# A change to a kernel

A Trainium2 kernel in raw Bass. Each change is traced through the code before it is run; then its result is given, and at the end why.

## The inputs

From the reference program:

~~~python
kernel_name = 'mk_gps_d1_gnn_r8_e2eb9b'
~~~

The reference program's inputs, by name, type and shape:

~~~text
x: float32 [6250, 256]
src: int32 [106250]
dst: int32 [106250]
edge_attr_64: float32 [106250, 64]
L0_gnn_u: float32 [64, 128]
L0_gnn_W1: float32 [448, 512]
L0_gnn_b1: float32 [512]
L0_gnn_W2: float32 [512, 256]
L0_gnn_b2: float32 [256]
L0_mix_Wq: float32 [4, 256, 256]
L0_mix_Wk: float32 [4, 256, 256]
L0_mix_Wv: float32 [4, 256, 256]
L0_mix_Wo: float32 [4, 256, 256]
L0_mix_bo: float32 [4, 256]
L0_mix_ln1_g: float32 [4, 256]
L0_mix_ln1_b: float32 [4, 256]
L0_mix_W1: float32 [4, 256, 1024]
L0_mix_b1: float32 [4, 1024]
L0_mix_W2: float32 [4, 1024, 256]
L0_mix_b2: float32 [4, 256]
L0_mix_ln2_g: float32 [4, 256]
L0_mix_ln2_b: float32 [4, 256]
L0_ffn_router_w: float32 [32, 256]
L0_ffn_router_b: float32 [32]
L0_ffn_W1: float32 [32, 256, 64]
L0_ffn_b1: float32 [32, 64]
L0_ffn_W2: float32 [32, 64, 256]
L0_ffn_b2: float32 [32, 256]
~~~

## The kernel

This version passes the check below. Parts that the changes do not touch are left out, as marked.

~~~python
from contextlib import ExitStack
import concourse.bass as bass
from concourse import mybir
F32 = mybir.dt.float32
F32R = mybir.dt.float32r
I32 = mybir.dt.int32
U16 = mybir.dt.uint16
BF16 = mybir.dt.bfloat16
U32 = mybir.dt.uint32
ALU = mybir.AluOpType
ACT = mybir.ActivationFunctionType
AX = mybir.AxisListType.X
P = 125
TILES = 50
D = 256
KC = D // 128
# ... lines 17 to 19 left out
GT = PAIR * P
# ... lines 21 to 33 left out
ESEGS = ETILES + TILES - 1
CH = 17
CHUNKS = ECOL // CH
GH = 512
GHC = GH // 128
GLOB = 128
EXP = 32
EXP_PART = 4
IDLE_SCATTER = 48
IDLE_SEGMENT = 1
EH = 64
YROW = D + 4
# ... lines 46 to 52 stand in the diff
RSQRT_MAGIC = float(0x5f3759df)
RND = 8388608.0
ROWS_LN = LAYERS * KC
NROW = 4 * ROWS_LN + LAYERS * FC + GHC + 1
NCONST = 10 + 128 // DH
SCALE = DH ** -0.25
SORT_AT = (2, 15)
SPARE = ETILES * SEG - EDGES
SPARE_P = SPARE // 2
XPIECE = 25
BLOCK_FIRST = (0, 4, 8, 12, 16, 20, 23)
BLOCK_LAST = (3, 7, 11, 15, 19, 22, 24)
# ... lines 65 to 84 left out
def build(nc, x, src, edge_attr, u, gW1, gb1, gW2, gb2, Wq, Wk, Wv, Wo, bo, ln1_g, ln1_b, mW1, mb1, mW2, mb2,
# ... lines 86 to 88 left out
    queries = [nc.dram_tensor(f"queries{i}", (N, D), F32, kind="Internal").ap() for i in range(2)]
    x_rows = x.rearrange("(p t) d -> p t d", t=TILES)
    query_rows = [q.rearrange("(p t) d -> p t d", t=TILES) for q in queries]
    edge_rows = edge_attr.rearrange("(p c) a -> p c a", c=ECOL)
    ctx = ExitStack()
    with ctx:
        def sb(name, shape, dt=F32, where=None):
            return (where or ctx).enter_context(nc.sbuf_tensor(name, shape, dt))
        def both(name, shape, where=None):
            return [sb(f"{name}_{n}", shape, F32R, where) for n in ("hi", "lo")]
        bank = [ctx.enter_context(nc.psum_tensor(f"bank{i}", [128, 512], F32)) for i in range(8)]
        PT, PQ, PQT, PM, PH0, PH1, PY, PS = bank
# ... lines 101 to 107 stand in the diff
        tri = sb("tri", [128, 128])
        cols = sb("cols", [128, NROW])
        iota_node = sb("iota_node", [128, P])
        iota_seg = sb("iota_seg", [128, ESEGS])
        iota_part = sb("iota_part", [128, 1])
        ekind = sb("ekind", [128, ESEGS])
        ekind_i = sb("ekind_i", [1, ESEGS], I32)
        efirst_i = sb("efirst_i", [1, ESEGS], I32)
        segtmp = sb("segtmp", [1, ESEGS])
        xst = sb("xst", [P, TILES, 2])
        cnt = sb("cnt", [P, TILES])
        tot = sb("tot", [P, TILES])
# ... lines 120 to 145 left out
        h2 = sb("h2", [128, KC, GT], F32, layers)
# ... lines 147 to 177 left out
        w1 = both("w1", [128, KC, FF], layers)
        w2 = both("w2", [128, FC, D], layers)
        graph_raw = ExitStack()
        raw_g1 = sb("raw_g1", [128, 3, GH], F32, graph_raw)
        raw_gu = sb("raw_gu", [128, GH], F32, graph_raw)
# ... lines 183 to 197 left out
        h1 = both("h1", [128, KC, GT], layers)
        qT = sb("qT", [128, KC, GT], F32, layers)
        qin = sb("qin", [P, PAIR, D], F32, layers)
        hid = [sb(f"hid{i}", [128, 2, GT], F32, layers) for i in range(2)]
        hidh = [both(f"hidh{i}", [128, 2, GT], layers) for i in range(2)]
# ... lines 203 to 220 left out
        g1 = both("g1", [128, 3, GH], gnn)
        g2 = both("g2", [128, GHC, D], gnn)
        gnn.close()
        experts = ExitStack()
        fmask = sb("fmask", [P, TILES, EXP], F32, experts)
        fprod = sb("fprod", [P, TILES, EXP], F32, experts)
        fpos = sb("fpos", [P, TILES], F32, experts)
        fpos_i = sb("fpos_i", [P, TILES], I32, experts)
        fexp = sb("fexp", [P, TILES], F32, experts)
        fkind = sb("fkind", [128, FSEGS], F32, experts)
        fkind_i = sb("fkind_i", [1, FSEGS], I32, experts)
# ... lines 232 to 240 stand in the diff
        experts.close()
        weights_place = sb("weights_place", [128, 2 * (3 * GH + GHC * D) + 2 * PAIR * D + TILES * (2 * EA + 2) - PAIR * D])
# ... lines 243 to 249 stand in the diff
        g1col = sb("g1col", [128, GHC])
        tail_half = sb("tail_half", [P, PAIR])
        asum = sb("asum", [P, PAIR, EA])
        an = sb("an", [P, PAIR, 2 * EA])
        crec = sb("crec", [P, 2, PAIR, 1])
        gbn = sb("gbn", [P, PAIR, 6])
        gmv = sb("gmv", [P, PAIR, 2])
        gve = sb("gve", [P, PAIR])
        logit = sb("logit", [P, PAIR, EXP])
        best = sb("best", [P, PAIR, 8])
        besti = sb("besti", [P, PAIR, 8], U32)
        chosen = sb("chosen", [P, PAIR, EXP])
        before_j = sb("before_j", [P, 2, PAIR, EXP])
        rank_j = sb("rank_j", [P, PAIR, EXP])
# ... lines 264 to 270 stand in the diff
        xn = staged[:, 0:PAIR * D].rearrange("p (j d) -> p j d", j=PAIR)
        rw_in = staged[0:EXP, PAIR * D:PAIR * D + D]
        fb1_r = staged[0:EXP, PAIR * D + D:PAIR * D + D + EH]
        def sems(names):
            return [ctx.enter_context(nc.semaphore(n)) for n in names.split()]
        src_loaded, rows_loaded, w_mix, w_1, w_2, w_b2 = sems("src_loaded rows_loaded w_mix w_1 w_2 w_b2")
        X_LOADED = [ctx.enter_context(nc.semaphore(f"x_loaded{i}")) for i in range(TILES // XPIECE)]
        gw_raw, gw_hi, gw_lo, rw_raw, f_w, attr0, attr1 = sems("gw_raw gw_hi gw_lo rw_raw f_w attr0 attr1")
        consts, cols_T, cols_ready = sems("consts cols_T cols_ready")
        v_step, p_step = sems("v_step p_step")
        r_cnt, sort_pe = sems("r_cnt sort_pe")
# ... lines 282 to 299 left out
        gcol_pe, gcol_ready, n_in0, n_in1, n_xn, n_an, n_T = sems("gcol_pe gcol_ready n_in0 n_in1 n_xn n_an n_T")
        n_hi, n_lo, n_H, n_relu, n_hhi, n_hlo, n_Y, n_x, n_y = sems("n_hi n_lo n_H n_relu n_hhi n_hlo n_Y n_x n_y")
        n_ve, n_root, n_sh = sems("n_ve n_root n_sh")
        n_z, n_zT, n_zTs, n_log, n_top, rw_T, rw_ready = sems("n_z n_zT n_zTs n_log n_top rw_T rw_ready")
        F_IN = [ctx.enter_context(nc.semaphore(f"f_in{i}")) for i in range(YIN)]
        f_bias, f_ones, f_scat, f_z = sems("f_bias f_ones f_scat f_z")
        f_T, f_zT, f_w1, f_h, f_hTs, f_o = sems("f_T f_zT f_w1 f_h f_hTs f_o")
# ... lines 307 to 309 left out
        def mm(o, left, right, start, stop):
            return nc.tensor.matmul(o, left, right, start=start, stop=stop, skip_group_check=True)
        def mm3(o, left, right, start, stop):
            (lh, ll), (rh, rl) = left, right
            mm(o, lh, rh, start, False)
            mm(o, lh, rl, False, False)
            return mm(o, ll, rh, False, stop)
# ... lines 317 to 322 left out
        def at(halves, *where):
            return [h[where] for h in halves]
# ... lines 325 to 327 left out
        def segments(eng, depth, body):
            def step(q, r, live):
                body(live, lambda d: (YIN * q + (r - d), (r - d) % YIN, q if r >= d else q - 1,
                                      (r - d) % OUTS, YIN // OUTS * q + (r - d) // OUTS))
            for r in range(YIN):
                step(0, r, lambda d, r=r: d <= r)
            with eng.Fori(1, FSEGS // YIN) as q:
                for r in range(YIN):
                    step(q, r, lambda d: True)
            for r in range(depth):
                step(FSEGS // YIN, r, lambda d, r=r: d > r)
# ... lines 339 to 378 left out
        def chunks(b, k=KC, n=GT):
            return b[:, 0:k * n].rearrange("p (k n) -> p k n", k=k)
        def pair(t, g, n=D):
            return t[:, bass.ds(g * PAIR, PAIR), 0:n]
# ... lines 383 to 386 left out
        def f32(ap):
            return ap.bitcast(F32)
        def seg_turns(t):
            return range(SEG_STEP * t, SEG_STEP * (t + 1)) if 0 <= t < GROUPS else ()
        def load_segment(eng, n):
            first = eng.value_load(efirst_i[0:1, n:n + 1], min_val=0, max_val=(ETILES - 1) * SEG)
# ... lines 393 to 395 left out
            eng.dma_start(rows_in[n % RIN][:, :, :],
                          edges_sorted[bass.ds(first, SEG), :].rearrange("(p r) c -> p r c", r=SEGR)).then_inc(S_IN[n % RIN], 16)
# ... lines 398 to 409 left out
        def _(sp):
            sp.dma_start(src_i[:, :], src.rearrange("(p c) -> p c", c=ECOL)).then_inc(src_loaded, 16)
            for i in range(TILES // XPIECE):
                w = slice(i * XPIECE, (i + 1) * XPIECE)
# ... lines 414 to 521 left out
            def load_experts(part):
                if part == 0:
                    sp.dma_start(fw2[EH:EH + 1, :], fb2.rearrange("(a e) h -> a (e h)", a=1)).then_inc(f_w, 16)
                e = slice(part * EXP_PART, (part + 1) * EXP_PART)
                for k in range(KC):
                    sp.dma_start(fw1[:, k, part * EXP_PART * EH:(part + 1) * EXP_PART * EH].rearrange("p (e h) -> p e h", h=EH),
                                 fW1[e, k * 128:(k + 1) * 128, :].rearrange("e p h -> p e h")).then_inc(f_w, 16)
                sp.dma_start(fw2[0:EH, part * EXP_PART * D:(part + 1) * EXP_PART * D].rearrange("p (e h) -> p e h", h=D),
# ... lines 530 to 538 left out
            for n in range(FSEGS):
                first = sp.value_load(ffirst_i[0:1, n:n + 1], min_val=0, max_val=N - P)
                if n >= YIN:
                    sp.wait_ge(f_row, n - YIN + 1)
                    sp.wait_ge(f_idx, 2 * (n - YIN + 1))
                sp.dma_start(yin[n % YIN][:, :], tokens_sorted[bass.ds(first, P), :]).then_inc(F_IN[n % YIN], 16)
        @block_.gpsimd
        def _(pool):
            nc.gpsimd.memset(ones[:, :], 1.0).then_inc(consts, 1)
# ... lines 548 to 554 left out
            nc.gpsimd.affine_select(out=ident[:, :], in_=ones[:, :], compare_op=ALU.is_equal, fill=0.0,
                                    base=0, pattern=[[-1, 128]], channel_multiplier=1).then_inc(consts, 1)
            nc.gpsimd.affine_select(out=tri[:, :], in_=ones[:, :], compare_op=ALU.is_gt, fill=0.0,
# ... lines 558 to 583 left out
            def scatter(span):
                for i in range(*span):
# ... lines 586 to 593 left out
                    nc.gpsimd.indirect_dma_start(
                        out=edges_sorted, out_offset=bass.IndirectOffsetOnAxis(ap=pos_i[:, i:i + 1], axis=0),
                        in_=stage[:, slot, j, :], in_offset=None).then_inc(SCATTERED[slot], 16)
            def seg_low(n):
# ... lines 598 to 604 left out
                nc.gpsimd.tensor_tensor(kb[:, n % 4, :], rows_in[n % RIN][:, :, EA], ekind[:, n:n + 1].to_broadcast((128, SEGR)),
                                        ALU.subtract).then_inc(s_kb, 1)
# ... lines 607 to 609 left out
                nc.gpsimd.tensor_tensor(ehl[n % 4][:, :, EA + 2:2 * EA + 2], rows_in[n % RIN][:, :, 0:EA],
                                        f32(ehl[n % 4][:, :, 0:EA]), ALU.subtract).then_inc(s_lo, 1)
# ... lines 612 to 650 left out
            for t in range(TILES):
                nc.gpsimd.indirect_dma_start(
                    out=tokens_sorted, out_offset=bass.IndirectOffsetOnAxis(ap=fpos_i[:, t:t + 1], axis=0),
# ... lines 654 to 657 left out
            for n in range(FSEGS):
                pool.wait_ge(f_row, n + 1)
                pool.wait_ge(f_idx, 2 * n + 2)
                nc.gpsimd.indirect_dma_start(
                    out=out, out_offset=bass.IndirectOffsetOnAxis(ap=oidx[n % OUTS][:, :], axis=0),
                    in_=orow[n % OUTS][:, :], in_offset=None, bounds_check=N - 1, oob_is_err=False).then_inc(F_OUT[n % OUTS], 16)
            for slot in range(OUTS):
                pool.wait_ge(F_OUT[slot], 16 * (FSEGS // OUTS))
        @block_.scalar
        def _(act):
# ... lines 668 to 671 left out
            nc.scalar.copy(cols[:, :], PS[:, 0:NROW]).then_inc(cols_ready, 1)
# ... lines 673 to 679 left out
            def gelu(l, g, c):
# ... lines 681 to 686 left out
                for j in range(2):
                    a = nc.scalar.activation(hid[c % 2][:, j, :], chunks(PH[c % 2])[:, j, :], ACT.Gelu,
# ... lines 689 to 693 left out
                nc.scalar.copy(hidh[c % 2][0][:, :, :], hid[c % 2][:, :, :]).then_inc(f_hi, 1)
            def copy_queries(l, g):
# ... lines 696 to 699 left out
                nc.scalar.copy(qT[:, :, :], chunks(PQT)).then_inc(q_copied, 1)
            def attention_high(l, g):
# ... lines 702 to 705 left out
                nc.scalar.copy(h1[0][:, :, :], chunks(PT)).then_inc(a_hi, 1)
            def key_affine(l, g):
# ... lines 708 to 712 left out
                for k in range(KC):
                    a = ident_act(h2[:, k, :], chunks(PT)[:, k, :], scale=gcol(LN1_G, l, k), bias=gcol(LN1_B, l, k))
                a.then_inc(k_h, 1)
            def copy_keys(l, g):
# ... lines 717 to 720 left out
                nc.scalar.copy(kr[m % KR][:, :, :], paired(PK)).then_inc(k_copied, 1)
# ... lines 722 to 728 left out
            def copy_max(l, b):
                act.wait_ge(m_bc, block(l, b) + 1)
                act.wait_ge(g_sub, nth(l, BLOCK_FIRST[b]))
                nc.scalar.copy(mbc[:, :], PK[0:P, D:2 * D]).then_inc(m_copied, 1)
# ... lines 733 to 743 left out
            def down_high(l):
# ... lines 745 to 747 left out
                nc.scalar.copy(w2[0][:, :, :], raw[:, :].rearrange("p (k n) -> p k n", k=FC)).then_inc(w2_hi, 1)
            def warm_gelu():
                nc.scalar.activation(gelu_warm[:, 1:2], gelu_warm[:, 0:1], ACT.Gelu)
            def seg_hi(n):
# ... lines 752 to 757 left out
                nc.scalar.copy(ehl[n % 4][:, :, 0:EA], rows_in[n % RIN][:, :, 0:EA]).then_inc(s_hi, 1)
# ... lines 759 to 832 left out
            nc.scalar.copy(g1[0][:, 0:2, :], raw_g1[:, 0:2, :]).then_inc(gw_hi, 1)
            nc.scalar.copy(g1[0][:, 2, :], raw_g1[:, 2, :]).then_inc(gw_hi, 1)
# ... lines 835 to 841 left out
            def graph_high(g):
                act.wait_ge(n_T, g + 1)
                act.wait_ge(n_H, 2 * g)
                nc.scalar.copy(cT[0][:, 0:2, :], chunks(PT)).then_inc(n_hi, 1)
                nc.scalar.copy(cT[0][:, 2, :], PS[:, 0:GT]).then_inc(n_hi, 1)
            def graph_relu(g, c):
                act.wait_ge(n_H, 2 * g + c + 1)
                if g:
                    act.wait_ge(n_hlo, 2 * (g - 1) + c + 1)
                for j in range(2):
                    a = nc.scalar.activation(ghid[c][:, j, :], chunks(PH[c])[:, j, :], ACT.Relu,
                                             bias=g1col[:, 2 * c + j:2 * c + j + 1])
# ... lines 854 to 862 stand in the diff
                for j in range(PAIR):
                    row = res[:, PAIR * g + j, :]
                    a = ident_act(zt[:, j, :], row[:, 0:D], scale=row[:, D:D + 1], bias=row[:, D + 1:D + 2])
                a.then_inc(n_z, 1)
            def route_copy(g):
                act.wait_ge(n_zT, g + 1)
                act.wait_ge(n_log, g)
                nc.scalar.copy(zT[:, :, :], chunks(PQ)).then_inc(n_zTs, 1)
            graph_input(0)
            nc.scalar.copy(g2[0][:, :, :], raw_g2[:, :, :]).then_inc(gw_hi, 1)
            act.wait_ge(rw_T, 1)
            nc.scalar.copy(rwT[:, :, :], chunks(PQ, KC, EXP)).then_inc(rw_ready, 1)
            nc.scalar.copy(fb1T[:, :], PQ[0:EH, KC * EXP:(KC + 1) * EXP]).then_inc(rw_ready, 1)
            for i in range(1, GROUPS + 6):
# ... lines 877 to 879 left out
                    graph_relu(i - 2, 0)
                if live(5):
                    route_copy(i - 5)
                if live(2):
                    graph_hidden_high(i - 2, 0)
                    graph_relu(i - 2, 1)
                if live(1):
                    graph_high(i - 1)
                if live(2):
                    graph_hidden_high(i - 2, 1)
                if live(0):
# ... lines 891 to 917 stand in the diff
            def moments(st, t):
                nc.vector.bn_stats(st[:, t, :], res_row(t)).then_inc(v_step, 1)
                steps[0] += 1
            steps = [0]
            def step_(instruction):
                instruction.then_inc(v_step, 1)
                steps[0] += 1
            def stepped():
                dve.wait_ge(v_step, steps[0])
            def variance(st, w):
                two_mean, half_diff, m2, diff2, var_sum, var = (w[:, r, :] for r in range(6))
                stepped()
                step_(nc.vector.tensor_tensor(two_mean, st[:, :, 1], st[:, :, 4], ALU.add))
                step_(nc.vector.tensor_tensor(half_diff, st[:, :, 1], st[:, :, 4], ALU.subtract))
# ... lines 932 to 957 left out
            def segment_tables(nk, width, segs, kind, kind_int, first_int, turn, o):
# ... lines 959 to 972 left out
                nc.vector.tensor_tensor(segtmp[:, 0:segs], iota_seg[0:1, 0:segs], kind[0:1, 0:segs], ALU.subtract).then_inc(sort_dve, 1)
# ... lines 974 to 976 left out
            def kind_mask(i):
                if i >= KINDS + MASKS:
                    dve.wait_ge(e_acc, 2 * (i - KINDS - MASKS + 1))
                elif i >= MASKS:
                    dve.wait_ge(e_rank, i - MASKS + 1)
                nc.vector.tensor_scalar(kmask[i % MASKS][:, :], kind16[:, :], float(i % KINDS), None, ALU.is_equal).then_inc(e_mask, 1)
            def kind_place(b):
                for h in range(2):
                    part = slice(h * HALF, (h + 1) * HALF)
# ... lines 986 to 988 left out
            def first_ranks():
                one = ones[0:BOTH, 0:1].to_broadcast((BOTH, HALF))
                dve.wait_ge(sort_pe, 1)
                nc.vector.tensor_tensor_scan(first_rank[:, 0:HALF], one, PH0[0:BOTH, 0:HALF], 0.0, ALU.mult, ALU.add).then_inc(sort_dve, 1)
                dve.wait_ge(e_rank, KINDS)
                dve.wait_ge(sort_dve, 1)
                nc.vector.tensor_tensor_scan(first_rank[:, HALF:ECOL], one, PH1[0:BOTH, 0:HALF], first_rank[:, HALF - 1:HALF],
# ... lines 996 to 999 left out
                for h in range(2):
                    part = slice(h * HALF, (h + 1) * HALF)
                    nc.vector.tensor_tensor(first_rank[:, part], first_rank[:, part], PH[h][0:BOTH, 0:HALF], ALU.subtract).then_inc(sort_dve, 1)
                dve.wait_ge(sort_dve, 5)
                dve.wait_ge(sort_pe, 2)
                step_(nc.vector.tensor_copy(kcol[0:UPPER, 4:5], PY[0:UPPER, 130:131]))
                step_(nc.vector.tensor_scalar(kcol[UPPER:BOTH, 4:5], PY[UPPER:BOTH, 130:131], -float(EDGES), None, ALU.add))
# ... lines 1007 to 1014 left out
                nc.vector.tensor_tensor(column[UPPER:BOTH, :], first_rank[UPPER:BOTH, :], scr[1][UPPER:BOTH, :], ALU.subtract).then_inc(sort_dve, 1)
            dve.wait_ge(consts, NCONST)
            nc.vector.tensor_copy(tri16[:, :], tri[:, :]).then_inc(e_mask, 1)
            nc.vector.tensor_tensor(row16[:, :], ident[0:BOTH, 0:KINDS], ident[0:BOTH, UPPER:BOTH], ALU.add).then_inc(e_mask, 1)
# ... lines 1019 to 1068 left out
            def normalise(o, g, mv, r):
                for j in range(PAIR):
                    a = nc.vector.tensor_scalar(o[:, j, :], res_row(PAIR * g + j), mv[:, j, 0:1], r[:, j:j + 1], ALU.subtract, ALU.mult)
# ... lines 1072 to 1085 left out
            def attention_low(l, g):
                dve.wait_ge(a_hi, nth(l, g) + 1)
                nc.vector.tensor_tensor(h1[1][:, :, :], chunks(PT), f32(h1[0][:, :, :]), ALU.subtract).then_inc(a_lo, 1)
# ... lines 1089 to 1097 left out
            def hidden_low(l, g, c):
                dve.wait_ge(f_hi, 4 * nth(l, g) + c + 1)
                nc.vector.tensor_tensor(hidh[c % 2][1][:, :, :], hid[c % 2][:, :, :], f32(hidh[c % 2][0][:, :, :]),
                                        ALU.subtract).then_inc(f_lo, 1)
            def forward_residual(l, g):
# ... lines 1103 to 1105 left out
                nc.vector.tensor_tensor(pair(res, g), pair(res, g), paired(PY), ALU.add).then_inc(f_res, 1)
# ... lines 1107 to 1132 left out
            def block_max(l, b):
# ... lines 1134 to 1140 left out
                if b == 0:
                    step_(nc.vector.tensor_reduce(now, chunks(PK, KC, P), AX, ALU.max))
                    stepped()
                else:
                    before = mrun[:, 1 - b % 2, :]
                    step_(nc.vector.tensor_reduce(mnew[:, :], chunks(PK, KC, P), AX, ALU.max))
# ... lines 1147 to 1151 left out
                for k in range(KC):
                    a = nc.vector.tensor_scalar(dg[:, k, :], ident[:, :], now[:, k:k + 1], None, ALU.mult)
                a.then_inc(m_diag, 1)
                if b > 0:
                    if n > 1:
                        dve.wait_ge(m_scale, (BLOCKS - 1) * l + b - 1)
                    nc.vector.tensor_tensor(fd[:, :], before, now, ALU.subtract).then_inc(m_fall, 1)
            def subtract_max(l, g):
# ... lines 1160 to 1164 left out
                nc.vector.tensor_tensor(ek[m % 2][:, :, :], kr[m % KR][:, :, :], mbc[:, :].unsqueeze(1).to_broadcast((P, PAIR, D)),
                                        ALU.subtract).then_inc(g_sub, 1)
# ... lines 1167 to 1169 left out
            def add_block(l, b):
# ... lines 1171 to 1173 left out
                if b == 0:
                    nc.vector.tensor_copy(esacc[:, :], PQT[:, 500:504:2])
                    nc.vector.tensor_copy(acc[:, :, :], chunks(PG, KC, D)).then_inc(g_acc, 1)
# ... lines 1177 to 1180 left out
                for k in range(KC):
                    f = fexp_k[:, b % 2, k:k + 1]
                    nc.vector.scalar_tensor_tensor(out=esacc[:, k:k + 1], in0=esacc[:, k:k + 1], scalar=f,
                                                   in1=PQT[:, 500 + 2 * k:501 + 2 * k], op0=ALU.mult, op1=ALU.add)
                for k in range(KC):
                    f = fexp_k[:, b % 2, k:k + 1]
                    a = nc.vector.scalar_tensor_tensor(out=acc[:, k, :], in0=acc[:, k, :], scalar=f, in1=chunks(o, KC, D)[:, k, :],
# ... lines 1188 to 1190 left out
            def softmax_queries(l, g):
# ... lines 1192 to 1198 left out
                nc.vector.tensor_tensor(qd[:, :, :].rearrange(heads, d=DH), q3,
                                        qstat[:, 0, :].unsqueeze(2).to_broadcast((P, PAIR * HEADS, DH)),
                                        ALU.subtract).then_inc(s_sub, 1)
# ... lines 1202 to 1213 left out
            def up_low(l, k):
                if k == 0:
                    dve.wait_ge(w1_hi, l + 1)
                a = nc.vector.scalar_tensor_tensor(out=w1[1][:, k, :], in0=raw[:, k * FF:(k + 1) * FF], scalar=gcol(LN2_G, l, k),
                                                   in1=f32(w1[0][:, k, :]), op0=ALU.mult, op1=ALU.subtract)
                if k == KC - 1:
                    a.then_inc(w1_lo, 1)
            def up_bias(l):
# ... lines 1222 to 1225 left out
                nc.vector.tensor_tensor(b1p[:, :], PH0[:, 0:2 * FC:2], cols[:, r:r + FC], ALU.add).then_inc(b1_ready, 1)
            def down_low(l):
                dve.wait_ge(w2_hi, l + 1)
                nc.vector.tensor_tensor(w2[1][:, :, :], raw[:, :].rearrange("p (k n) -> p k n", k=FC), f32(w2[0][:, :, :]),
                                        ALU.subtract).then_inc(w2_lo, 1)
            def context(l):
# ... lines 1232 to 1238 left out
                for k in range(KC):
                    a = nc.vector.tensor_scalar(gn[:, k, :], chunks(PT, KC, D)[:, k, :], gcol(LN1_G, l, k), gcol(LN1_B, l, k),
# ... lines 1241 to 1245 left out
                nc.vector.tensor_tensor(ct[:, :, :], chunks(PH1, KC, 128), blockmask[:, :].unsqueeze(1).to_broadcast((128, KC, 128)),
# ... lines 1247 to 1250 left out
                nc.vector.scalar_tensor_tensor(out=mmat[:, :, :], in0=bo_b[:, :].unsqueeze(1).to_broadcast((128, KC, D)),
                                               scalar=1.0 / HEADS, in1=chunks(PY, KC, D), op0=ALU.mult, op1=ALU.add).then_inc(c_ready, 1)
            def seg_tiles(n, count):
                _, tiles = nc.values_load_multi_w_load_instructions(
                    ekind_i[0:1, n:n + count], engines=[mybir.EngineType.DVE], min_val=0, max_val=TILES - 1)
                return tiles
            def seg_add(n, tile):
                o = agg[:, bass.ds(tile, 1), :].rearrange("p a c -> p (a c)")
# ... lines 1259 to 1287 left out
            def key_step(t):
# ... lines 1289 to 1304 left out
                if t == TABLES_AT:
                    segment_tables(KINDS, SEG, ESEGS, ekind, ekind_i, efirst_i, 0, PY)
# ... lines 1307 to 1401 left out
            nc.vector.tensor_tensor(g1[1][:, 0:2, :], raw_g1[:, 0:2, :], f32(g1[0][:, 0:2, :]), ALU.subtract).then_inc(gw_lo, 1)
            nc.vector.tensor_tensor(g1[1][:, 2, :], raw_g1[:, 2, :], f32(g1[0][:, 2, :]), ALU.subtract).then_inc(gw_lo, 1)
            dve.wait_ge(gcol_pe, 1)
            nc.vector.tensor_tensor(g1col[:, :], PM[:, 0:2 * GHC:2], cols[:, NROW - 1 - GHC:NROW - 1], ALU.add).then_inc(gcol_ready, 1)
# ... lines 1406 to 1412 left out
                stepped()
                step_(nc.vector.reciprocal(crec[:, 1, :, :], crec[:, 0, :, :]))
            def graph_means(g):
                stepped()
                dve.wait_ge(n_T, g)
                twice = (P, PAIR, 2, EA)
                nc.vector.tensor_tensor(an[:, :, :].rearrange("p j (r a) -> p j r a", r=2), asum[:, :, :].unsqueeze(2).to_broadcast(twice),
                                        crec[:, 1, :, :].unsqueeze(3).to_broadcast(twice), ALU.mult).then_inc(n_an, 1)
            def graph_low(g):
                dve.wait_ge(n_hi, 2 * g + 2)
                nc.vector.tensor_tensor(cT[1][:, 0:2, :], chunks(PT), f32(cT[0][:, 0:2, :]), ALU.subtract).then_inc(n_lo, 1)
# ... lines 1424 to 1430 stand in the diff
                nc.vector.tensor_tensor(pair(res, g), pair(res, g), paired(PY), ALU.add).then_inc(n_y, 1)
                dve.wait_ge(n_y, g + 1)
                if g:
                    dve.wait_ge(n_sh, g)
                stepped()
                for j in range(PAIR):
                    step_(nc.vector.bn_stats(gbn[:, j, :], res_row(PAIR * g + j)))
                stepped()
                for j in range(PAIR):
                    step_(nc.vector.bn_aggr(gmv[:, j, :], gbn[:, j, :]))
                stepped()
# ... lines 1442 to 1446 left out
            def route_logits(g):
# ... lines 1448 to 1450 left out
                nc.vector.tensor_tensor(logit[:, :, :], PM[0:P, 0:PAIR * EXP].rearrange("p (j e) -> p j e", j=PAIR),
# ... lines 1452 to 1482 left out
            nc.vector.tensor_tensor(g2[1][:, :, :], raw_g2[:, :, :], f32(g2[0][:, :, :]), ALU.subtract).then_inc(gw_lo, 1)
# ... lines 1484 to 1516 left out
            nc.vector.tensor_copy(tot[:, 0:EXP], PS[0:P, 64:64 + EXP]).then_inc(sort_dve, 1)
            dve.wait_ge(sort_dve, SORT_AT[1] + 1)
            nc.vector.tensor_tensor_scan(totinc[:, 0:EXP], ones[0:P, 0:EXP], tot[:, 0:EXP], 0.0, ALU.mult, ALU.add).then_inc(sort_dve, 1)
            dve.wait_ge(sort_dve, SORT_AT[1] + 2)
            nc.vector.tensor_tensor(base[:, 0:EXP], totinc[:, 0:EXP], tot[:, 0:EXP], ALU.subtract).then_inc(sort_dve, 1)
            dve.wait_ge(sort_dve, SORT_AT[1] + 3)
            nc.vector.tensor_tensor(base[:, 0:EXP], base[:, 0:EXP], PS[0:P, 0:EXP], ALU.add).then_inc(sort_dve, 1)
            nc.vector.tensor_copy(kcol[0:EXP, 0:1], PS[0:EXP, 128:129]).then_inc(sort_dve, 1)
            dve.wait_ge(sort_dve, SORT_AT[1] + 4)
            stepped()
            step_(nc.vector.tensor_tensor(fprod[:, :, :], fmask[:, :, :], by_tile(base[:, 0:EXP]), ALU.mult))
            stepped()
            step_(nc.vector.tensor_reduce(fpos[:, :], fprod[:, :, :], AX, ALU.add))
# ... lines 1530 to 1546 stand in the diff
                    nc.vector.tensor_scalar(omiss[:, :], y[:, D + 3:D + 4], fkind[0:P, n:n + 1], float(4 * N),
                                            ALU.not_equal, ALU.mult).then_inc(f_idx, 1)
                    dve.wait_ge(f_idx, 2 * n + 1)
                    dve.wait_ge(F_OUT[n % OUTS], 16 * (n // OUTS))
                    nc.vector.tensor_tensor(oidx[n % OUTS][:, :], omiss[:, :], y[:, D + 2:D + 3], ALU.add).then_inc(f_idx, 1)
                    dve.wait_ge(f_o, n + 1)
                    nc.vector.scalar_tensor_tensor(out=orow[n % OUTS][:, :], in0=O_BANK[n % 3][0:P, 0:D], scalar=0.0, in1=y[:, 0:D],
                                                   op0=ALU.max, op1=ALU.add).then_inc(f_row, 1)
        @block_.tensor
        def _(pe):
            def transposes(o, i, n, k=KC):
                for j in range(PAIR):
                    for c in range(k):
                        a = nc.tensor.transpose(o[0:128, c, j * n:(j + 1) * n], i[:, j, c * 128:(c + 1) * 128], ident[0:n, 0:n])
                return a
            pe.wait_ge(consts, NCONST)
            def count_edges(k):
                pe.wait_ge(e_mask, SELECTORS + k + 1)
                for h in range(2):
                    a = mm(PH[h][0:BOTH, 0:HALF], count16[0:P, KINDS - 1 - k:KINDS - 1 - k + BOTH],
# ... lines 1567 to 1570 left out
            def edge_starts():
                pe.wait_ge(sort_dve, 5)
                mm(PY[0:BOTH, 130:131], tri[0:BOTH, 0:BOTH], kcol[:, 0:1], True, True).then_inc(sort_pe, 1)
            def edge_table():
                pe.wait_ge(sort_dve, SORT_AT[0] + 10)
                mm(PY[:, 0:ESEGS], ones[0:KINDS, :], cmp[0:KINDS, 0:ESEGS], True, True).then_inc(sort_pe, 1)
            def rank_edges(b):
# ... lines 1578 to 1580 left out
                for h in range(2):
                    part = slice(h * HALF, (h + 1) * HALF)
                    if b:
                        pe.wait_ge(e_acc, 2 * (b - 1) + h + 1)
                    mm(PH[h][0:P, 0:HALF], tri16[0:P, 0:P], kmask[(KINDS + b) % MASKS][:, part], True, False)
                    mm(PH[h][0:P, 0:HALF], row16[:, b:b + 1].to_broadcast((BOTH, P)), column[:, part], False, True).then_inc(e_rank, 1)
            def transpose_queries(l, g):
# ... lines 1588 to 1592 left out
                transposes(chunks(PQT), qin, P).then_inc(q_T, 1)
            def attend(l, g):
# ... lines 1595 to 1600 left out
                for j in range(PAIR):
                    for k in range(KC):
                        a = mm(PMQ[0:P, j * D:(j + 1) * D], qT[:, k, j * P:(j + 1) * P], mmat[:, k, :], k == 0, k == KC - 1)
                a.then_inc(a_prod, 1)
            def attention_transpose(l, g):
# ... lines 1606 to 1610 left out
                transposes(chunks(PT), xh1, P).then_inc(a_xT, 1)
            def up(l, g, c):
# ... lines 1613 to 1620 left out
                for m in range(2):
                    for k in range(KC):
                        a = mm3(chunks(PH[c % 2])[:, m, :], at(w1, slice(None), k, slice((2 * c + m) * 128, (2 * c + m + 1) * 128)),
                                at(h1, slice(None), k, slice(None)), k == 0, k == KC - 1)
                a.then_inc(f_up, 1)
            def down(l, g, c):
# ... lines 1627 to 1633 left out
                for m in range(2):
                    for j in range(PAIR):
                        a = mm3(PY[0:P, j * D:(j + 1) * D], at(hidh[c % 2], slice(None), m, slice(j * P, (j + 1) * P)),
                                at(w2, slice(None), 2 * c + m, slice(None)),
                                c == 0 and m == 0 and j == 0, c == FC // 2 - 1 and m == 1)
                a.then_inc(f_dn, 1)
            def key_transpose(l, g):
# ... lines 1641 to 1646 left out
                transposes(chunks(PT), xh2[m % XR], P).then_inc(k_xT, 1)
            def keys(l, g):
# ... lines 1649 to 1656 left out
                for j in range(PAIR):
                    for k in range(KC):
                        a = mm(PK[0:P, j * D:(j + 1) * D], h2[:, k, j * P:(j + 1) * P], wqk[:, k, 0:D], k == 0, k == KC - 1)
                a.then_inc(k_prod, 1)
            def queries_of(l, g):
# ... lines 1662 to 1666 left out
                for j in range(PAIR):
                    for k in range(KC):
                        a = mm(PMQ[0:P, j * D:(j + 1) * D], h2[:, k, j * P:(j + 1) * P], wqk[:, k, D:2 * D], k == 0, k == KC - 1)
                a.then_inc(s_prod, 1)
            def max_transpose(l, b):
                pe.wait_ge(m_pair, block(l, b) + 1)
                for k in range(KC):
                    a = nc.tensor.transpose(PK[:, k * P:(k + 1) * P], km[:, k * 128:(k + 1) * 128], ident[0:P, 0:P])
                a.then_inc(m_T, 1)
            def max_broadcast(l, b):
                pe.wait_ge(m_diag, block(l, b) + 1)
                mm(PK[0:P, D:2 * D], ones[:, 0:P], dg[:, :, :].rearrange("p k n -> p (k n)"), True, True).then_inc(m_bc, 1)
            def weigh(l, g):
# ... lines 1680 to 1685 left out
                elif first_of_block(g) and block(l, b):
                    pe.wait_ge(g_acc, block(l, b))
                for j in range(PAIR):
                    for h in range(KC):
                        a = mm(o[:, h * D:(h + 1) * D], ek[m % 2][:, j, h * 128:(h + 1) * 128], xh2[m % XR][:, j, :],
                               first_of_block(g) and j == 0 and h == 0, False)
                a.then_inc(g_prod, 1)
            def sum_transpose(l, b, after):
# ... lines 1694 to 1698 left out
                for h in range(KC):
                    for j in range(PAIR):
                        a = mm(PQT[:, 500 + 2 * h:502 + 2 * h], es[:, j, h * 128:(h + 1) * 128], ones[0:P, 0:2], j == 0, j == PAIR - 1)
                a.then_inc(g_sumT, 1)
            def up_bias(l, part):
# ... lines 1704 to 1708 left out
                for c in part:
                    for k in range(KC):
                        a = mm(PH0[:, 2 * c:2 * c + 1], raw[:, k * FF + c * 128:k * FF + (c + 1) * 128], gcol(LN2_B, l, k), k == 0, k == KC - 1)
                a.then_inc(b1_pe, 1)
            def context(l):
                pe.wait_ge(c_scaled, l + 1)
                for h in range(KC):
                    for k in range(KC):
                        a = nc.tensor.transpose(PT[:, k * D + h * 128:k * D + (h + 1) * 128], acc[:, h, k * 128:(k + 1) * 128], ident[:, :])
# ... lines 1718 to 1721 left out
                for h in range(KC):
                    for k in range(KC):
                        a = mm(PH1[:, h * 128:(h + 1) * 128], raw_vo[:, 0, k, h * 128:(h + 1) * 128],
# ... lines 1725 to 1728 left out
                for h in range(KC):
                    a = mm(PY[:, h * D:(h + 1) * D], ct[:, h, :], raw_vo[:, 1, h, :], True, True)
                a.then_inc(c_out, 1)
            def segment(n):
# ... lines 1733 to 1738 left out
                for j in range(SEGR):
                    a = mm(SEG_BANK[n % 2][0:P, 0:2 * EA + 2], oh[n % 4][:, j, :], ehl[n % 4][:, j, :], j == 0, j == SEGR - 1)
# ... lines 1741 to 1847 left out
            nc.tensor.transpose(PS[:, 0:NROW], colrows[:, :], ident[0:NROW, 0:NROW]).then_inc(cols_T, 1)
# ... lines 1849 to 1851 left out
            def graph_transpose(g):
# ... lines 1853 to 1855 left out
                transposes(chunks(PT), xn, P)
                for j in range(PAIR):
                    a = nc.tensor.transpose(PS[:, j * P:(j + 1) * P], an[:, j, :], ident[0:P, 0:P])
                a.then_inc(n_T, 1)
            def graph_up(g, c):
                pe.wait_ge(n_lo, 2 * g + 2)
                if g == 0:
                    pe.wait_ge(gw_lo, 2)
# ... lines 1864 to 1866 left out
                for m in range(2):
                    hc = slice((2 * c + m) * 128, (2 * c + m + 1) * 128)
                    for k in range(KC):
                        mm3(chunks(PH[c])[:, m, :], at(g1, slice(None), k, hc), at(cT, slice(None), k, slice(None)), k == 0, False)
                    for half in range(2):
                        a = mm(chunks(PH[c])[:, m, :], g1[half][:, 2, hc], cT[0][:, 2, :], False, half == 1)
                a.then_inc(n_H, 1)
            def graph_down(g, c):
                if g == 0:
                    pe.wait_ge(gw_lo, 3)
                if c == 0:
                    pe.wait_ge(n_y, g)
# ... lines 1879 to 1885 stand in the diff
                pe.wait_ge(n_z, g + 1)
                pe.wait_ge(n_zTs, g)
                pe.wait_ge(rw_ready, 2)
                transposes(chunks(PQ), zt, P).then_inc(n_zT, 1)
            def route_logits(g):
                pe.wait_ge(n_zTs, g + 1)
                pe.wait_ge(n_top, g)
                for j in range(PAIR):
                    for k in range(KC):
                        a = mm(PM[0:P, j * EXP:(j + 1) * EXP], zT[:, k, j * P:(j + 1) * P], rwT[:, k, :], k == 0, k == KC - 1)
                a.then_inc(n_log, 1)
            pe.wait_ge(s_add, ESEGS)
            pe.wait_ge(gw_raw, 80)
            for c in range(GHC):
                a = mm(PM[:, 2 * c:2 * c + 1], raw_gu[:, c * 128:(c + 1) * 128], cols[:, NROW - 1:NROW], True, True)
            a.then_inc(gcol_pe, 1)
            graph_transpose(0)
            pe.wait_ge(rw_raw, 48)
            for k in range(KC):
                nc.tensor.transpose(PQ[:, k * EXP:(k + 1) * EXP], rw_in[:, k * 128:(k + 1) * 128], ident[0:EXP, 0:EXP])
            nc.tensor.transpose(PQ[0:EH, KC * EXP:(KC + 1) * EXP], fb1_r, ident[0:EXP, 0:EXP]).then_inc(rw_T, 1)
# ... lines 1907 to 1917 left out
                if live(1):
                    graph_transpose(i - 1)
                if live(3):
                    graph_down(i - 3, 0)
                    graph_down(i - 3, 1)
            pe.wait_ge(r_cnt, 1)
            mm(PS[0:P, 0:EXP], tri[0:P, 0:P], cnt[:, 0:EXP], True, True)
            mm(PS[0:P, 64:64 + EXP], ones[0:P, 0:P], cnt[:, 0:EXP], True, True)
            mm(PS[0:EXP, 128:130], cnt[:, 0:EXP], ones[0:P, 0:2], True, True).then_inc(sort_pe, 1)
            pe.wait_ge(sort_dve, SORT_AT[1] + 5)
            mm(PS[0:EXP, 130:131], tri[0:EXP, 0:EXP], kcol[0:EXP, 0:1], True, True).then_inc(sort_pe, 1)
# ... lines 1929 to 1967 stand in the diff
    return nc
INPUTS = ["x", "src", "edge_attr_64", "L0_gnn_u", "L0_gnn_W1", "L0_gnn_b1", "L0_gnn_W2", "L0_gnn_b2", "L0_mix_Wq", "L0_mix_Wk",
          "L0_mix_Wv", "L0_mix_Wo", "L0_mix_bo", "L0_mix_ln1_g", "L0_mix_ln1_b", "L0_mix_W1", "L0_mix_b1", "L0_mix_W2",
          "L0_mix_b2", "L0_mix_ln2_g", "L0_mix_ln2_b", "L0_ffn_router_w", "L0_ffn_router_b", "L0_ffn_W1", "L0_ffn_b1",
          "L0_ffn_W2", "L0_ffn_b2"]
def kernel(**inputs):
    import numpy as np
    import concourse.bacc as bacc
    from concourse.bass_utils import run_bass_kernel_spmd
    nc = bacc.Bacc("TRN2", target_bir_lowering=False, num_devices=1)
    arrays, args = {}, []
# ... lines 1979 to 1986 left out
~~~

## The check

Each version is built for the chip and then run in the instruction-level simulator with its race detector on. The run must end, and the outputs must be finite and agree with the reference within bounds. A version can fail by a data race, a semaphore race, a deadlock, NaN or inf, wrong values, a read of memory that it has not written, or a refusal by the build. The simulator fills memory that was never written with NaN and refuses most reads of bytes that still belong to an earlier tile.

## Change 1, to the kernel above

~~~diff
--- before.py
+++ after.py
@@ -46,7 +46,7 @@
 FSEGS = TILES + EXP - 1
 RIN = 6
 SEG_STEP = 6
-YIN = 9
+YIN = 12
 OUTS = 3
 LOADED_GAP = 9472
 EPS = 1e-5
@@ -101,7 +101,7 @@
         PK, PMQ, PG, PGL = PQ, PM, PS, PY
         PH = [PH0, PH1]
         SEG_BANK = [PK, PG]
-        ZS_BANK, O_BANK = [PT, PQ, PQT], [PH0, PH1, PY]
+        ZS_BANK, H_BANK, O_BANK = [PT, PQ], [PM, PS], [PH0, PH1, PY]
         res = sb("res", [P, TILES, YROW])
         ident = sb("ident", [128, 128])
         ones = sb("ones", [128, 128])
@@ -232,9 +232,9 @@
         ffirst_i = sb("ffirst_i", [1, FSEGS], I32, experts)
         yin = [sb(f"yin{i}", [P, YROW], F32, experts) for i in range(YIN)]
         zs = [sb(f"zs{i}", [P, D], F32, experts) for i in range(2)]
-        zsT = [sb(f"zsT{i}", [128, KC, P], F32, experts) for i in range(2)]
+        zsT = [sb(f"zsT{i}", [128, KC, P], F32, experts) for i in range(3)]
         w1s = [sb(f"w1s{i}", [128, KC, EH], F32, experts) for i in range(3)]
-        hsT = [sb(f"hsT{i}", [EH + 1, P], F32, experts) for i in range(2)]
+        hsT = [sb(f"hsT{i}", [EH + 1, P], F32, experts) for i in range(3)]
         orow = [sb(f"orow{i}", [P, D], F32, experts) for i in range(OUTS)]
         omiss = sb("omiss", [P, 1], F32, experts)
         oidx = [sb(f"oidx{i}", [P, 1], I32, experts) for i in range(OUTS)]
@@ -243,7 +243,8 @@
         fw1 = sb("fw1", [128, KC, EXP * EH])
         loaded_place = sb("loaded_place", [128, LOADED_GAP // 4])
         fw2 = sb("fw2", [EH + 1, EXP * D])
-        raw_place = sb("raw_place", [128, 4 * GH + 16])
+        odd_place = [both(f"ghh_odd{i}", [128, 2, GT]) for i in range(2)]
+        raw_end = sb("raw_end", [128, 64])
         rb_b = sb("rb_b", [P, EXP])
         rwT = sb("rwT", [128, KC, EXP])
         fb1T = sb("fb1T", [EH, EXP])
@@ -264,7 +265,7 @@
         frank = sb("frank", [P, TILES])
         cT = both("cT", [128, 3, GT])
         ghid = [sb(f"ghid{i}", [128, 2, GT]) for i in range(2)]
-        ghh = [both(f"ghh{i}", [128, 2, GT]) for i in range(2)]
+        ghh = [[both(f"ghh{i}", [128, 2, GT]) for i in range(2)], odd_place]
         zt = sb("zt", [P, PAIR, D])
         zT = sb("zT", [128, KC, GT])
         staged = stage.rearrange("p s c r -> p (s c r)")
@@ -854,9 +855,12 @@
                 a.then_inc(n_relu, 1)
             def graph_hidden_high(g, c):
                 act.wait_ge(n_relu, 2 * g + c + 1)
-                if g:
-                    act.wait_ge(n_Y, 2 * (g - 1) + c + 1)
-                nc.scalar.copy(ghh[c][0][:, :, :], ghid[c][:, :, :]).then_inc(n_hhi, 1)
+                if g >= 2:
+                    act.wait_ge(n_Y, 2 * (g - 2) + c + 1)
+                elif g == 1:
+                    act.wait_ge(gw_lo, 2)
+                    act.wait_ge(gcol_pe, 1)
+                nc.scalar.copy(ghh[g % 2][c][0][:, :, :], ghid[c][:, :, :]).then_inc(n_hhi, 1)
             def route_input(g):
                 act.wait_ge(n_sh, g + 1)
                 act.wait_ge(n_zT, g)
@@ -891,27 +895,29 @@
                     graph_input(i)
                 if live(4):
                     route_input(i - 4)
-            act.wait_ge(f_bias, 2)
+            act.wait_ge(f_bias, 3)
             act.wait_ge(r_table, 2)
             act.wait_ge(f_w, 16 * (3 * (EXP // EXP_PART) + 1))
             experts_of = {}
-            for i in range(FSEGS + 2):
+            for i in range(FSEGS + 3):
                 if i < FSEGS:
-                    e = experts_of[i] = act.value_load(fkind_i[0:1, i:i + 1], min_val=0, max_val=EXP - 1)
-                    if i >= 3:
-                        act.wait_ge(f_h, i - 2)
-                    nc.scalar.copy(w1s[i % 3][:, :, :], fw1[:, :, bass.ds(e * EH, EH)]).then_inc(f_w1, 1)
                     act.wait_ge(F_IN[i % YIN], 16 * (i // YIN + 1))
                     if i >= 2:
                         act.wait_ge(f_T, i - 1)
                     y = yin[i % YIN]
                     ident_act(zs[i % 2][:, :], y[:, 0:D], scale=y[:, D:D + 1], bias=y[:, D + 1:D + 2]).then_inc(f_z, 1)
-                if i >= 2:
-                    n = i - 2
+                if 0 <= i - 1 < FSEGS:
+                    n = i - 1
+                    e = experts_of[n] = act.value_load(fkind_i[0:1, n:n + 1], min_val=0, max_val=EXP - 1)
+                    if n >= 3:
+                        act.wait_ge(f_h, n - 2)
+                    nc.scalar.copy(w1s[n % 3][:, :, :], fw1[:, :, bass.ds(e * EH, EH)]).then_inc(f_w1, 1)
+                if i >= 3:
+                    n = i - 3
                     act.wait_ge(f_h, n + 1)
-                    if n >= 2:
-                        act.wait_ge(f_o, n - 1)
-                    nc.scalar.activation(hsT[n % 2][0:EH, :], PM[0:EH, (n % 3) * P:(n % 3 + 1) * P], ACT.Relu,
+                    if n >= 3:
+                        act.wait_ge(f_o, n - 2)
+                    nc.scalar.activation(hsT[n % 3][0:EH, :], H_BANK[n % 2][0:EH, 0:P], ACT.Relu,
                                          bias=fb1T[:, bass.ds(experts_of[n], 1)]).then_inc(f_hTs, 1)
         @block_.vector
         def _(dve):
@@ -1424,7 +1430,7 @@
                 nc.vector.tensor_tensor(cT[0][EA:2 * EA, 2, :], PS[EA:2 * EA, 0:GT], f32(cT[0][EA:2 * EA, 2, :]), ALU.subtract).then_inc(n_lo, 1)
             def graph_hidden_low(g, c):
                 dve.wait_ge(n_hhi, 2 * g + c + 1)
-                nc.vector.tensor_tensor(ghh[c][1][:, :, :], ghid[c][:, :, :], f32(ghh[c][0][:, :, :]), ALU.subtract).then_inc(n_hlo, 1)
+                nc.vector.tensor_tensor(ghh[g % 2][c][1][:, :, :], ghid[c][:, :, :], f32(ghh[g % 2][c][0][:, :, :]), ALU.subtract).then_inc(n_hlo, 1)
             def graph_residual(g):
                 dve.wait_ge(n_x, g + 1)
                 dve.wait_ge(n_Y, 2 * g + 2)
@@ -1530,17 +1536,17 @@
             stepped()
             nc.vector.tensor_tensor(fpos_i[:, :], fpos[:, :], frank[:, :], ALU.add).then_inc(f_posi, 1)
             segment_tables(EXP, P, FSEGS, fkind, fkind_i, ffirst_i, 1, PS)
-            for i in range(2):
+            for i in range(3):
                 nc.vector.memset(hsT[i][EH:EH + 1, :], 1.0).then_inc(f_bias, 1)
-            for i in range(1, FSEGS + 3):
+            for i in range(1, FSEGS + 5):
                 if i - 1 < FSEGS:
                     n = i - 1
                     dve.wait_ge(f_T, n + 1)
-                    if n >= 2:
-                        dve.wait_ge(f_h, n - 1)
-                    nc.vector.tensor_copy(zsT[n % 2][:, :, :], chunks(ZS_BANK[n % 3], KC, P)).then_inc(f_zT, 1)
-                if i >= 3:
-                    n = i - 3
+                    if n >= 3:
+                        dve.wait_ge(f_h, n - 2)
+                    nc.vector.tensor_copy(zsT[n % 3][:, :, :], chunks(ZS_BANK[n % 2], KC, P)).then_inc(f_zT, 1)
+                if i >= 5:
+                    n = i - 5
                     y = yin[n % YIN]
                     dve.wait_ge(f_idx, 2 * n)
                     dve.wait_ge(F_IN[n % YIN], 16 * (n // YIN + 1))
@@ -1879,7 +1885,7 @@
                 pe.wait_ge(n_hlo, 2 * g + c + 1)
                 for m in range(2):
                     for j in range(PAIR):
-                        a = mm3(PY[0:P, j * D:(j + 1) * D], at(ghh[c], slice(None), m, slice(j * P, (j + 1) * P)),
+                        a = mm3(PY[0:P, j * D:(j + 1) * D], at(ghh[g % 2][c], slice(None), m, slice(j * P, (j + 1) * P)),
                                 at(g2, slice(None), 2 * c + m, slice(None)), c == 0 and m == 0 and j == 0, c == 1 and m == 1)
                 a.then_inc(n_Y, 1)
             def route_transpose(g):
@@ -1929,39 +1935,39 @@
             pe.wait_ge(sort_dve, SORT_AT[1] + 10)
             mm(PS[:, 0:FSEGS], ones[0:EXP, :], cmp[0:EXP, 0:FSEGS], True, True).then_inc(sort_pe, 1)
             pe.wait_ge(f_w, 16 * (3 * (EXP // EXP_PART) + 1))
-            pe.wait_ge(f_bias, 2)
+            pe.wait_ge(f_bias, 3)
             pe.wait_ge(rw_ready, 2)
             pe.wait_ge(r_table, 2)
             def idle_product():
-                mm(PS[:, 256:256 + 128], ident[:, :], ones[:, :], True, True)
+                mm(PQT[:, 0:128], ident[:, :], ones[:, :], True, True)
             pe.wait_ge(f_ones, 3)
             for _ in range(IDLE_SCATTER):
                 idle_product()
             experts_of = {}
-            for i in range(1, FSEGS + 3):
-                if i >= 3:
-                    n = i - 3
+            for i in range(1, FSEGS + 5):
+                if i >= 5:
+                    n = i - 5
                     pe.wait_ge(f_hTs, n + 1)
                     if n >= 3:
                         pe.wait_ge(f_row, n - 2)
-                    mm(O_BANK[n % 3][0:P, 0:D], hsT[n % 2][:, :], fw2[:, bass.ds(experts_of[n] * D, D)], True, True).then_inc(f_o, 1)
-                if 0 <= i - 2 < FSEGS:
-                    n = i - 2
+                    mm(O_BANK[n % 3][0:P, 0:D], hsT[n % 3][:, :], fw2[:, bass.ds(experts_of[n] * D, D)], True, True).then_inc(f_o, 1)
+                if 0 <= i - 3 < FSEGS:
+                    n = i - 3
                     experts_of[n] = pe.value_load(fkind_i[0:1, n:n + 1], min_val=0, max_val=EXP - 1)
                     pe.wait_ge(f_w1, n + 1)
                     pe.wait_ge(f_zT, n + 1)
-                    if n >= 3:
-                        pe.wait_ge(f_hTs, n - 2)
+                    if n >= 2:
+                        pe.wait_ge(f_hTs, n - 1)
                     for k in range(KC):
-                        a = mm(PM[0:EH, (n % 3) * P:(n % 3 + 1) * P], w1s[n % 3][:, k, :], zsT[n % 2][:, k, :], k == 0, k == KC - 1)
+                        a = mm(H_BANK[n % 2][0:EH, 0:P], w1s[n % 3][:, k, :], zsT[n % 3][:, k, :], k == 0, k == KC - 1)
                     a.then_inc(f_h, 1)
                 if i - 1 < FSEGS:
                     n = i - 1
                     pe.wait_ge(f_z, n + 1)
-                    if n >= 3:
-                        pe.wait_ge(f_zT, n - 2)
+                    if n >= 2:
+                        pe.wait_ge(f_zT, n - 1)
                     for k in range(KC):
-                        a = nc.tensor.transpose(ZS_BANK[n % 3][:, k * P:(k + 1) * P], zs[n % 2][:, k * 128:(k + 1) * 128], ident[0:P, 0:P])
+                        a = nc.tensor.transpose(ZS_BANK[n % 2][:, k * P:(k + 1) * P], zs[n % 2][:, k * 128:(k + 1) * 128], ident[0:P, 0:P])
                     a.then_inc(f_T, 1)
                 for _ in range(IDLE_SEGMENT):
                     idle_product()
~~~

### Trace

1. The hunks, in order.
- `YIN` 9 to 12: count of `yin` buffers, `F_IN` semaphores, slot and lap arithmetic `n % YIN`, `n // YIN`, and the helper `segments`.
- Banks: `ZS_BANK` becomes [PT, PQ], new `H_BANK` = [PM, PS]; PQT is freed.
- `zsT` and `hsT` grow from 2 to 3 buffers inside `experts`.
- `raw_place` is replaced by `odd_place` (four F32R tiles [128, 2, GT]) and `raw_end`.
- `ghh` becomes two sets indexed `g % 2`, the odd set being `odd_place`.
- `graph_hidden_high`: waits on `n_Y` two groups back, or on `gw_lo`, `gcol_pe` for g == 1.
- ScalarE expert loop: `f_bias` 3, stages at i, i-1, i-3, reads `H_BANK`.
- `graph_hidden_low` and `graph_down`: index `ghh[g % 2][c]`.
- VectorE expert loop: three memsets, stages at i-1 and i-5.
- TensorE expert loop: idle product moves from PS to PQT, stages at i-1, i-3, i-5.

2. `YIN` and the lap counts. FSEGS = 50 + 32 - 1 = 81, which is 9 x 9 but not a multiple of 12. Does a loop depend on divisibility? `segments` uses `FSEGS // YIN`, but every printed expert loop is a python `range` over FSEGS and no printed line calls `segments`. ScalarE waits `F_IN[i % YIN] >= 16 * (i // YIN + 1)`: i = 0 gives slot 0, 16; i = 12 slot 0, 32; i = 80 slot 8, 112, the seventh load of that slot (8, 20, ..., 80). The load of n waits `f_row >= n - 11` and `f_idx >= 2 * (n - 11)`, which covers the VectorE reads of segment n - 12. The ScalarE read of that segment precedes them through `f_z`, `f_T`, `f_zT`, `f_h`, `f_hTs`, `f_o`. The final `F_OUT` wait uses `FSEGS // OUTS` = 27, untouched by `YIN`.

3. SBUF space and the overlay. PAIR is defined in lines left out; `BLOCK_LAST` ending at 24 with TILES = 50 gives 25 groups, PAIR = 2, GT = 250. `experts` grows per partition by 3 x 1040 + 1000 + 500 = 4620 bytes. It is closed before `weights_place`, so it overlays that region: 2 x (1536 + 1024) + 1024 + 50 x (2 EA + 2) - 512 floats. `an` is transposed into 128 partitions, so 2 EA = 128, giving 12132 floats, 48528 bytes. Experts total: `fmask`, `fprod` 12800; `yin` 12480; `zs` 2048; `zsT` 3000; `w1s` 1536; `hsT` 1500; `orow` 3072; tables about 1600; near 38000 bytes. The tiles end before `fw1`. What else `experts` overlays is unchanged at its base, and the tiles added are first written after the sort tables, as their siblings are.

4. `odd_place` against the raw graph weights. `raw_place` held 2064 floats, 8256 bytes; the replacement is 4 x 2000 + 256 = 8256 bytes, so later tiles keep their place up to alignment padding. The size 4 x GH matches `raw_g1` (6144 bytes) plus `raw_gu` (2048 bytes), which the odd set now overlays. Who last reads those? ScalarE copies `raw_g1` with `gw_hi`, VectorE reads it twice with `gw_lo` (values 1, 2) as the low part of those copies, and TensorE reads `raw_gu` ending in `gcol_pe`. The first write, g = 1, c = 0, waits `gw_lo >= 2` and `gcol_pe >= 1`. The VectorE write of the low half waits `n_hhi >= 3`, which follows it. `raw_g2` is read later (`gw_lo` 3); its allocation is left out. Even so, the copy waits `n_relu >= 3`, behind `graph_up(1, 0)`. The printed readers of the overlaid bytes are covered.

5. Reuse of `ghh[g % 2][c]`. The writer of group g waits `n_Y >= 2(g-2) + c + 1`: g = 2, c = 0 needs 1, the increment of `graph_down(0, 0)`, last reader of `ghh[0][0]`; g = 24, c = 1 needs 46, that of `graph_down(22, 1)`. The earlier VectorE read of the high half is ordered before that product by `pe.wait_ge(n_hlo, 2 * g + c + 1)`. `ghid` keeps its `n_hlo` wait in `graph_relu`, and PY keeps `n_y`. The wait is weaker than before, so it adds no cycle.

6. `ZS_BANK` with two banks. Transposes of n wait `f_zT >= n - 1`: n = 2 into PT needs the copy of segment 0 from PT complete; n = 80 needs 79 copies, segments 0 to 78. The VectorE copy of n waits `f_T >= n + 1`, and `f_h >= n - 2` frees `zsT[n % 3]` (n = 3 needs product 0). `zs[i % 2]` keeps its `f_T >= i - 1` wait.

7. `H_BANK`. The product of n waits `f_hTs >= n - 1`: n = 2 into PM follows the Relu of segment 0. n = 1 writes PS for the first time in this phase; the earlier readers of PS are the sort and `segment_tables`, all on VectorE ahead of the memsets, and TensorE waits `r_table >= 2`, the wait that guarded the idle product into PS before. The `r_table` increments are left out; independently, the product waits `f_zT >= 2`, from a later VectorE instruction. Each group opens with `k == 0` as start, on a bank of its own. The Trainium skill, "PSUM — Partial Sum Buffer", says two engines collide on one bank and quadrant even at different columns; here ScalarE reads bank n % 2 while TensorE can only be on the other, and the idle product has left PS.

8. PQT as idle target. No printed expert stage reads it now, and the printed graph phase uses PT, PS, PQ, PM, PH, PY only. Its last readers lie in the layers phase, upstream of the waits before `idle_product`.

9. `hsT` and `w1s`. Three memsets give `f_bias` = 3, matching both waits; row EH of `hsT[2]` is written at start partition 64 like the other two. The Relu of n waits `f_o >= n - 2` (n = 3 needs output product 0, reader of `hsT[0]`). `w1s[n % 3]` waits `f_h >= n - 2`. `experts_of[n]` on ScalarE is set at trip n + 1, used at n + 3; on TensorE set at n + 3, used at n + 5; the last trips, i = 83 and i = 85, reach n = 80.

10. Deadlock, by trip index. ScalarE trip i needs `f_T` from TensorE trip i - 1, `f_h >= i - 3` (trip i - 1), then `f_h >= i - 2`, product i - 3, issued in TensorE trip i. That product needs `f_w1` of ScalarE trip i - 2, `f_zT` of VectorE trip i - 2, `f_hTs` of Relu i - 5 at ScalarE trip i - 2. The output product n = i - 5 needs that same Relu and `f_row` of segment i - 8, VectorE trip i - 3. The transpose needs `zs` of ScalarE trip i - 1. VectorE trip i needs TensorE trip i only. The load of n needs VectorE trip n - 7. TensorE depends only on earlier trips, so no cycle forms.

11. Weighing. No printed line leaves a fault. The riskiest new access is the first write into `odd_place` over the raw weights, closed by `act.wait_ge(gw_lo, 2)` and `act.wait_ge(gcol_pe, 1)`; the residual risk is layout in lines left out. The forecast is a pass.

Verdict before the run: it passes the check (chance of passing: 77 in 100).

### Result

The version passed the check. It also gave the right result on a Trainium2 chip.

## Why change 1 passed

A near version failed with a data race:

~~~text
PsumBankConflict: PSUM bank conflict (core 0): Activation READ(bank3) and the earlier PE WRITE(bank3) both use PSUM bank 3, partitions 0-31, and nothing orders them: the earlier instruction is PE instruction #16050 and engine Activation is only synchronized with PE instructions through #16045.
Prior Instruction I-50879 :  PE Matmult out=[dt.float32@bank3_set+125:[[512, 64], [1, 125]]] in=[dt.float32@zsT1_set+125:[[250, 128], [1, 125]], dt.float32@w1s1_set+64:[[128, 128], [1, 64]]] start_tensor_calc=False stop_tensor_calc=True tile_size=(128, 64) tile_position=(0, 0)  update:S[f_h]++1
[cut]
~~~

From that version to this one (the hunks that bear on the fault; one other is left out):

~~~diff
--- before.py
+++ after.py
@@ -102,5 +102,5 @@
         PH = [PH0, PH1]
         SEG_BANK = [PK, PG]
-        ZS_BANK, O_BANK = [PT, PQ, PQT], [PH0, PH1, PY]
+        ZS_BANK, H_BANK, O_BANK = [PT, PQ], [PM, PS], [PH0, PH1, PY]
         res = sb("res", [P, TILES, YROW])
         ident = sb("ident", [128, 128])
@@ -918,5 +918,5 @@
                     if n >= 3:
                         act.wait_ge(f_o, n - 2)
-                    nc.scalar.activation(hsT[n % 3][0:EH, :], PM[0:EH, (n % 3) * P:(n % 3 + 1) * P], ACT.Relu,
+                    nc.scalar.activation(hsT[n % 3][0:EH, :], H_BANK[n % 2][0:EH, 0:P], ACT.Relu,
                                          bias=fb1T[:, bass.ds(experts_of[n], 1)]).then_inc(f_hTs, 1)
         @block_.vector
@@ -1940,5 +1940,5 @@
             pe.wait_ge(r_table, 2)
             def idle_product():
-                mm(PS[:, 256:256 + 128], ident[:, :], ones[:, :], True, True)
+                mm(PQT[:, 0:128], ident[:, :], ones[:, :], True, True)
             pe.wait_ge(f_ones, 3)
             for _ in range(IDLE_SCATTER):
@@ -1957,16 +1957,16 @@
                     pe.wait_ge(f_w1, n + 1)
                     pe.wait_ge(f_zT, n + 1)
-                    if n >= 3:
-                        pe.wait_ge(f_hTs, n - 2)
+                    if n >= 2:
+                        pe.wait_ge(f_hTs, n - 1)
                     for k in range(KC):
-                        a = mm(PM[0:EH, (n % 3) * P:(n % 3 + 1) * P], w1s[n % 3][:, k, :], zsT[n % 3][:, k, :], k == 0, k == KC - 1)
+                        a = mm(H_BANK[n % 2][0:EH, 0:P], w1s[n % 3][:, k, :], zsT[n % 3][:, k, :], k == 0, k == KC - 1)
                     a.then_inc(f_h, 1)
                 if i - 1 < FSEGS:
                     n = i - 1
                     pe.wait_ge(f_z, n + 1)
-                    if n >= 3:
-                        pe.wait_ge(f_zT, n - 2)
+                    if n >= 2:
+                        pe.wait_ge(f_zT, n - 1)
                     for k in range(KC):
-                        a = nc.tensor.transpose(ZS_BANK[n % 3][:, k * P:(k + 1) * P], zs[n % 2][:, k * 128:(k + 1) * 128], ident[0:P, 0:P])
+                        a = nc.tensor.transpose(ZS_BANK[n % 2][:, k * P:(k + 1) * P], zs[n % 2][:, k * 128:(k + 1) * 128], ident[0:P, 0:P])
                     a.then_inc(f_T, 1)
                 for _ in range(IDLE_SEGMENT):
~~~

The weak place is the PSUM hand-off from the hidden product to its Relu. The rule comes from the Trainium skill, "PSUM — Partial Sum Buffer": two engines on one bank and quadrant collide even at different columns. The message agrees with it.

The near version kept all segments in `PM`, bank 3, at columns `(n % 3) * P`. The named write is the `k == KC - 1` product of a segment with n % 3 = 1 (`bank3_set+125`, `zsT1`, `w1s1`). The read is likely the Relu of segment 0, whose `act.wait_ge(f_h, n + 1)` covers product 0 alone, against product 1.

The same `PM` column slices stand in the kernel before change 1, which passed. There product n + 1 is issued in the same trip as output product n, behind its `pe.wait_ge(f_hTs, n + 1)`, so Relu n was complete. With stages at i - 3 and i - 5, that wait reaches only Relu n - 1.

`H_BANK[n % 2]` puts neighbouring segments in PM and PS. Segments n and n - 2 share a bank and are ordered by `pe.wait_ge(f_hTs, n - 1)`, the value the output stage of that trip already waits for, so the alternation is the deciding edit. `idle_product` moves to PQT, else it would write PS under the odd Relus (not run).

The trace in hindsight. Step 7 decided it, by the bank rule and the `f_hTs` wait. Step 11 ranked `odd_place` riskiest; the near run failed at step 7's place.

Step 7's readers of PS, "all on VectorE", is false: ScalarE reads PS in `graph_high` and in the `cols` copy. Step 10's "needs TensorE trip i only" is false: VectorE also waits on `F_IN` and `F_OUT`.

Left-out lines carried step 3 (PAIR, EA inferred), step 4 (overlay guessed from sizes, `raw_g2` left open), step 7 (`r_table`) and step 8 (earlier PQT readers). The build and the race detector settle space, overlay and those orderings for this run.

To carry over. When a change widens the distance between pipeline stages, recheck each PSUM bank that TensorE writes and another engine reads for consecutive items, since a wait belonging to a different stage may have been what kept them apart. Column slices of one bank are not separate buffers.
